# A change to a kernel

A Trainium2 kernel in Tile for eight cores. Each change is traced through the code before it is run; then its result is given, and at the end why.

## The inputs

From the reference program:

~~~python
kernel_name = 'mk_seq_postln_d1_jaxref_r8_02c4b4'
_drawn_inputs = setup_float32
def setup_float32(seed: int=0):
    np.random.seed(seed)
    _w = jnp.asarray
    def _L0_attn_setup():
        import jax, jax.numpy as jnp
        import numpy as np
        DIM = 128
        HEADS = 16
        DIM_HEAD = DIM // HEADS
        LATENT = DIM // 4
        SCALE = DIM_HEAD ** (-0.5)
        key = jax.random.key(0)
        ks = jax.random.split(key, 8)
        B, S = (2, 256)
        init = lambda k, shape, fan_in: jax.random.normal(k, shape, jnp.float32) * fan_in ** (-0.5)
        return {'x': jax.random.normal(ks[0], (B, S, DIM), jnp.float32), 'Wq': init(ks[1], (DIM, DIM), DIM), 'bq': jnp.zeros((DIM,), jnp.float32), 'Wl': init(ks[2], (DIM, LATENT), DIM), 'bl': jnp.zeros((LATENT,), jnp.float32), 'Wk': init(ks[3], (LATENT, DIM), LATENT), 'bk': jnp.zeros((DIM,), jnp.float32), 'Wv': init(ks[4], (LATENT, DIM), LATENT), 'bv': jnp.zeros((DIM,), jnp.float32), 'Wo': init(ks[5], (DIM, DIM), DIM), 'bo': jnp.zeros((DIM,), jnp.float32)}
    _L0_attn_in = _L0_attn_setup()
    def _L0_ffn_setup():
        import jax, jax.numpy as jnp
        import numpy as np
        B, L, H, E, FF, C = (4, 256, 128, 8, 512, 2)
        key = jax.random.key(0)
        ks = jax.random.split(key, 6)
        s = 0.02
        return {'x': jax.random.normal(ks[0], (B, L, H), dtype=jnp.float32), 'Wg': jax.random.normal(ks[1], (H, E), dtype=jnp.float32) * s, 'W1': jax.random.normal(ks[2], (E, H, FF), dtype=jnp.float32) * s, 'b1': jnp.zeros((E, FF), dtype=jnp.float32), 'W2': jax.random.normal(ks[3], (E, FF, H), dtype=jnp.float32) * s, 'b2': jnp.zeros((E, H), dtype=jnp.float32)}
    _L0_ffn_in = _L0_ffn_setup()
    _d = {'L0_attn_x': _L0_attn_in['x'], 'L0_attn_Wq': _L0_attn_in['Wq'], 'L0_attn_bq': _L0_attn_in['bq'], 'L0_attn_Wl': _L0_attn_in['Wl'], 'L0_attn_bl': _L0_attn_in['bl'], 'L0_attn_Wk': _L0_attn_in['Wk'], 'L0_attn_bk': _L0_attn_in['bk'], 'L0_attn_Wv': _L0_attn_in['Wv'], 'L0_attn_bv': _L0_attn_in['bv'], 'L0_attn_Wo': _L0_attn_in['Wo'], 'L0_attn_bo': _L0_attn_in['bo'], 'L0_ffn_Wg': _L0_ffn_in['Wg'], 'L0_ffn_W1': _L0_ffn_in['W1'], 'L0_ffn_b1': _L0_ffn_in['b1'], 'L0_ffn_W2': _L0_ffn_in['W2'], 'L0_ffn_b2': _L0_ffn_in['b2']}
    _x0 = _d['L0_attn_x']
    _d['L0_attn_x'] = jax.random.normal(jax.random.fold_in(jax.random.key(0), 1), (16, 256, 128), dtype=_x0.dtype)
    del _x0
    return _d
def setup_float32(seed=0):
    import zlib
    import numpy as np
    out = dict(_drawn_inputs(seed))
    spreads = {'L0_attn_bq': (0.0, 0.436),
     'L0_attn_bl': (0.0, 0.1),
     'L0_attn_bk': (0.0, 0.8),
     'L0_attn_bv': (0.0, 0.1),
     'L0_attn_bo': (0.0, 0.1),
     'L0_ffn_b1': (0.0, 0.427),
     'L0_ffn_b2': (0.0, 0.1)}
    factors = {}
    for name, (base, spread) in spreads.items():
        noise = np.random.default_rng([zlib.crc32(name.encode()), seed]).standard_normal(out[name].shape)
        drawn = base * np.exp(spread * noise) if base else spread * noise
        out[name] = jnp.asarray(drawn.astype(out[name].dtype))
    for name, factor in factors.items():
        out[name] = (out[name] * factor).astype(out[name].dtype)
    return out
def setup_inputs():
    return {k: jnp.asarray(v).astype(jnp.bfloat16) for k, v in setup_float32(0).items()}
~~~

## The kernel

This version passes the check below. Lines that stand in the diff are not repeated here, as marked.

~~~python
import numpy as np
import ml_dtypes
import concourse.bass as bass
from concourse import mybir
BF16 = mybir.dt.bfloat16
FP16 = mybir.dt.float16
F32 = mybir.dt.float32
# ... lines 8 to 13 stand in the diff
LAT = 32
E = 8
FF = 512
K_SEL = 1024
# ... lines 18 to 24 stand in the diff
def _consts():
    p = np.arange(128)
    ident = np.eye(128, dtype=np.float32)
    cbf = ident.astype(ml_dtypes.bfloat16)
    cols = []
    for v in range(4):
        cols.append(((p % 32) // 8 == v).astype(np.float32))
    c = p % NCAND
    for i in range(NITER):
        cols.append(2.0 * (c + 1) / 17.0 ** (i + 1))
    for i in range(NITER):
        cols.append(np.full(128, 2.0 / 17.0 ** (i + 1)))
    cf = np.stack(cols, axis=1).astype(np.float32)
    cf = np.concatenate([cf, ident], axis=1).astype(np.float32)
    c16 = (p[:, None] % NCAND == np.arange(NCAND)[None, :]).astype(np.float16)
    return cbf, np.ascontiguousarray(cf), c16
def kernel(tc, ins, outs):
    nc = tc.nc
    out = outs[0]
    x_d = ins["L0_attn_x"]
    cbf_np, cf_np, c16_np = _consts()
    cbf_d = nc.inline_tensor(cbf_np, name="k_cbf")
    cf_d = nc.inline_tensor(cf_np, name="k_cf")
# ... lines 48 to 54 stand in the diff
        o_mine = wp.tile([128, 4, 128], BF16, name="o_mine")
        o_all = wp.tile([128, 8, 512], BF16, name="o_all")
# ... lines 57 to 102 stand in the diff
                nc.sync.dma_start(out=w1[:, es, :], in_=W1[es].rearrange("e h f -> h e f"))
                nc.sync.dma_start(out=w10[:, es, :],
                                  in_=W1[es, 0:1, :].rearrange("e h f -> h e f").broadcast_to([128, 4, FF]))
            for g in range(2):
# ... lines 107 to 311 stand in the diff
        for r in range(4):
            (nc.sync if r % 2 == 0 else nc.scalar).dma_start(out=ov[:, 2 * r:2 * r + 2], in_=oa[:, 2 * r:2 * r + 2])
~~~

## The check

Each version is built for the chip and then run in the instruction-level simulator with its race detector on. The run must end, and the outputs must be finite and agree with the reference within bounds. A version can fail by a data race, a semaphore race, a deadlock, NaN or inf, wrong values, a read of memory that it has not written, or a refusal by the build. The simulator fills memory that was never written with NaN and refuses most reads of bytes that still belong to an earlier tile. Tile gives a tile its slot at its first write; tiles of one tag take their slots in the order in which the code first writes them, while other ready work may be reordered; a deadlock over slots is found when the kernel is built. The race detector takes semaphore waits and drains, with what follows from them, as order. Queue order serves between TensorE's matmuls and transposes, except in the row-tile case below; on another engine it does not order a compute instruction's write after an earlier compute instruction's read, whatever the distance. It also counts as data races, when nothing orders them, two engines on one PSUM bank and 32-partition quadrant, reads included; two matmuls from different row tiles of one tiling mode into one bank and quadrant; and two Pool instructions in which different Q7 cores both read or both write the same 16 partitions, the cores being counted from each operand's start partition. A wait on an engine's compute instruction covers its earlier compute instructions. Most reads of SBUF or PSUM bytes last written under another tensor's name are refused, padding included.

## Change 1, to the kernel above

~~~diff
--- before.py
+++ after.py
@@ -8,6 +8,7 @@
 ALU = mybir.AluOpType
 ACTF = mybir.ActivationFunctionType
 AX = mybir.AxisListType
+ET = mybir.EngineType
 DIM = 128
 NH = 16
 DH = 8
@@ -18,7 +19,7 @@
 EPS = 1e-5
 SCALE = DH ** -0.5
 NCAND = 16
-NITER = 7
+NITER = 6
 GROUPS = [list(range(8))]
 def input_shard_spec():
     return {"L0_attn_x": (("core_a", "core_b", "hbm"), None, None)}
@@ -48,7 +49,8 @@
     c16_d = nc.inline_tensor(c16_np, name="k_c16")
     NCF = cf_np.shape[1]
     with tc.sbuf_pool(name="w", bufs=1) as wp, tc.sbuf_pool(name="work", bufs=4) as kp, \
-            tc.psum_pool(name="big", bufs=3) as bigp, tc.psum_pool(name="small", bufs=2) as smp:
+            tc.psum_pool(name="big", bufs=3) as bigp, tc.psum_pool(name="small", bufs=1) as smp, \
+            tc.manual_schedule(engines={ET.PE, ET.Activation, ET.DVE, ET.Pool, ET.SP}):
         a2a_in = wp.tile([128, 512], F32, name="a2a_in")
         a2a_out = wp.tile([128, 512], F32, name="a2a_out")
         tau_all = wp.tile([1, 8, 1], F32, name="tau_all")
@@ -57,46 +59,52 @@
         with tc.collective(replica_groups=GROUPS, shared_outs=[a2a_out[:], tau_all[:], o_all[:]], sems=3) as cc:
             s_a2a, s_tau, s_out = cc.sems
             x_sb = wp.tile([128, 4, 128], BF16, name="x_sb")
-            for b in range(2):
-                nc.sync.dma_start(out=x_sb[:, 2 * b:2 * b + 2, :], in_=x_d[b].rearrange("(p i) d -> p i d", i=2))
             cbf = wp.tile([128, 128], BF16, name="cbf")
-            nc.scalar.dma_start(out=cbf[:], in_=cbf_d[:, :])
             ident = cbf[:, 0:128]
             wl = wp.tile([128, LAT], BF16, name="wl")
-            nc.scalar.dma_start(out=wl[:], in_=ins["L0_attn_Wl"][:, :])
             wq = wp.tile([128, 128], BF16, name="wq")
+            wk = wp.tile([LAT + 1, 128], BF16, name="wk")
+            wv = wp.tile([LAT + 1, 128], BF16, name="wv")
+            bl = wp.tile([1, LAT], BF16, name="bl")
+            bq = wp.tile([1, 128], BF16, name="bq")
+            bo = wp.tile([1, 128], BF16, name="bo")
+            wo = wp.tile([128, 128], BF16, name="wo")
+            cf = wp.tile([128, NCF], F32, name="cf")
+            m16 = wp.tile([128, NCAND], FP16, name="m16")
+            wg = wp.tile([128, E], BF16, name="wg")
+            wg0 = wp.tile([128, E], BF16, name="wg0")
+            w1 = wp.tile([128, E, FF], BF16, name="w1")
+            w10 = wp.tile([128, E, FF], BF16, name="w10")
+            w2 = wp.tile([128, E, 4, 128], BF16, name="w2")
+            b2b = wp.tile([128, E, 128], BF16, name="b2b")
+            dum = wp.tile([1, 8], F32, name="dum")
+            ones_row = wp.tile([1, 256], BF16, name="ones_row")
+            nc.vector.memset(dum[:], 0.0)
+            nc.vector.memset(ones_row[:], 1.0)
+            def xload(eng, b):
+                eng.dma_start(out=x_sb[:, 2 * b:2 * b + 2, :], in_=x_d[b].rearrange("(p i) d -> p i d", i=2))
+            xload(nc.sync, 0)
+            nc.scalar.dma_start(out=cbf[:], in_=cbf_d[:, :])
+            nc.sync.dma_start(out=wl[:], in_=ins["L0_attn_Wl"][:, :])
             nc.scalar.dma_start(out=wq[:], in_=ins["L0_attn_Wq"][:, :])
-            wk = wp.tile([LAT + 1, 128], BF16, name="wk")
             nc.sync.dma_start(out=wk[0:LAT, :], in_=ins["L0_attn_Wk"][:, :])
-            nc.sync.dma_start(out=wk[LAT:LAT + 1, :], in_=ins["L0_attn_bk"][:].unsqueeze(0))
-            wv = wp.tile([LAT + 1, 128], BF16, name="wv")
-            nc.sync.dma_start(out=wv[0:LAT, :], in_=ins["L0_attn_Wv"][:, :])
-            nc.sync.dma_start(out=wv[LAT:LAT + 1, :], in_=ins["L0_attn_bv"][:].unsqueeze(0))
-            bq = wp.tile([128, 1], BF16, name="bq")
-            nc.gpsimd.dma_start(out=bq[:], in_=ins["L0_attn_bq"][:].unsqueeze(1))
-            bl = wp.tile([LAT, 1], BF16, name="bl")
-            nc.gpsimd.dma_start(out=bl[:], in_=ins["L0_attn_bl"][:].unsqueeze(1))
-            cf = wp.tile([128, NCF], F32, name="cf")
-            nc.gpsimd.dma_start(out=cf[:], in_=cf_d[:, :])
+            nc.sync.dma_start(out=cf[:], in_=cf_d[:, :])
+            nc.scalar.dma_start(out=wv[0:LAT, :], in_=ins["L0_attn_Wv"][:, :])
+            xload(nc.sync, 1)
+            nc.gpsimd.dma_start(out=bl[:], in_=ins["L0_attn_bl"][:].unsqueeze(0))
+            nc.gpsimd.dma_start(out=bq[:], in_=ins["L0_attn_bq"][:].unsqueeze(0))
+            nc.gpsimd.dma_start(out=wk[LAT:LAT + 1, :], in_=ins["L0_attn_bk"][:].unsqueeze(0))
+            nc.gpsimd.dma_start(out=wv[LAT:LAT + 1, :], in_=ins["L0_attn_bv"][:].unsqueeze(0))
             vmask = cf[:, 0:4]
             offc = cf[:, 4:4 + NITER]
             stepc = cf[:, 4 + NITER:4 + 2 * NITER]
             identf = cf[:, 4 + 2 * NITER:4 + 2 * NITER + 128]
-            wo = wp.tile([128, 128], BF16, name="wo")
-            nc.gpsimd.dma_start(out=wo[:], in_=ins["L0_attn_Wo"][:, :])
-            bo = wp.tile([1, 128], BF16, name="bo")
-            nc.gpsimd.dma_start(out=bo[:], in_=ins["L0_attn_bo"][:].unsqueeze(0))
-            m16 = wp.tile([128, NCAND], FP16, name="m16")
-            nc.gpsimd.dma_start(out=m16[:], in_=c16_d[:, :])
-            wg = wp.tile([128, E], BF16, name="wg")
-            nc.gpsimd.dma_start(out=wg[:], in_=ins["L0_ffn_Wg"][:, :])
-            wg0 = wp.tile([128, E], BF16, name="wg0")
-            nc.gpsimd.dma_start(out=wg0[:], in_=ins["L0_ffn_Wg"][0:1, :].partition_broadcast(128).squeeze(1)
-                                if False else ins["L0_ffn_Wg"][0:1, :].broadcast_to([128, E]))
-            w1 = wp.tile([128, E, FF], BF16, name="w1")
-            w10 = wp.tile([128, E, FF], BF16, name="w10")
-            w2 = wp.tile([128, E, 4, 128], BF16, name="w2")
-            b2b = wp.tile([128, E, 128], BF16, name="b2b")
+            nc.scalar.activation(dum[:], dum[:], ACTF.Exp)
+            nc.sync.dma_start(out=wo[:], in_=ins["L0_attn_Wo"][:, :])
+            nc.sync.dma_start(out=bo[:], in_=ins["L0_attn_bo"][:].unsqueeze(0))
+            nc.sync.dma_start(out=m16[:], in_=c16_d[:, :])
+            nc.sync.dma_start(out=wg[:], in_=ins["L0_ffn_Wg"][:, :])
+            nc.sync.dma_start(out=wg0[:], in_=ins["L0_ffn_Wg"][0:1, :].broadcast_to([128, E]))
             W1 = ins["L0_ffn_W1"]
             for g in range(2):
                 es = slice(4 * g, 4 * g + 4)
@@ -107,205 +115,388 @@
                 es = slice(4 * g, 4 * g + 4)
                 nc.sync.dma_start(out=w2[:, es], in_=ins["L0_ffn_W2"][es].rearrange("e (c p) h -> p e c h", p=128))
             nc.sync.dma_start(out=b2b[:], in_=ins["L0_ffn_b2"][:, :].unsqueeze(0).broadcast_to([128, E, 128]))
-            ones_row = wp.tile([1, 128], BF16, name="ones_row")
-            nc.vector.memset(ones_row[:], 1.0)
             ones_f = wp.tile([1, 128], F32, name="ones_f")
+            mhalf = wp.tile([128, 4], F32, name="mhalf")
+            half = wp.tile([128, 1], F32, name="half")
+            onesb = wp.tile([128, 128], BF16, name="onesb")
+            latT = wp.tile([LAT + 1, 512], BF16, name="latT")
+            vaug = wp.tile([128, 4, NH, DH + 1], BF16, name="vaug")
+            ht = wp.tile([128, 4, 128], BF16, name="ht")
+            nc.vector.memset(latT[LAT:LAT + 1, :], 1.0)
+            nc.vector.memset(vaug[:], 1.0)
+            nc.vector.memset(ht[:, :, 0:1], 1.0)
             nc.vector.memset(ones_f[:], 1.0)
-            mhalf = wp.tile([128, 4], F32, name="mhalf")
             nc.vector.memset(mhalf[:], -0.5)
-            half = wp.tile([128, 1], F32, name="half")
             nc.vector.memset(half[:], 0.5)
-            latT = wp.tile([LAT + 1, 512], BF16, name="latT")
-            nc.vector.memset(latT[LAT:LAT + 1, :], 1.0)
-            vaug = wp.tile([128, 4, NH, DH + 1], BF16, name="vaug")
-            nc.vector.memset(vaug[:], 1.0)
+            nc.vector.memset(onesb[:], 1.0)
             xT = wp.tile([128, 512], BF16, name="xT")
-            t_ps = smp.tile([128, 512], BF16, name="t_ps", tag="sm")
-            for t in range(4):
-                nc.tensor.transpose(t_ps[:, t * 128:(t + 1) * 128], x_sb[:, t, :], ident)
-            nc.vector.tensor_copy(xT[:], t_ps[:])
-            lat_ps = smp.tile([LAT, 512], F32, name="lat_ps", tag="sm")
-            nc.tensor.matmul(lat_ps[:], lhsT=wl[:], rhs=xT[:], start=True, stop=True)
-            nc.scalar.activation(latT[0:LAT, :], lat_ps[:], ACTF.Identity, bias=bl[:])
-            pr = bigp.tile([128, 2, 512], F32, name="pr", tag="bg")
-            nc.tensor.matmul(pr[:, 0, :], lhsT=wq[:], rhs=xT[:], start=True, stop=True)
-            nc.tensor.matmul(pr[:, 1, :], lhsT=wk[:], rhs=latT[:], start=True, stop=True)
             qT = wp.tile([128, 512], BF16, name="qT")
-            nc.scalar.activation(qT[:], pr[:, 0, :], ACTF.Identity, bias=bq[:])
             kT = wp.tile([128, 512], BF16, name="kT")
-            nc.vector.tensor_copy(kT[:], pr[:, 1, :])
             qm = wp.tile([128, 2, 4, 256], BF16, name="qm")
-            for b in range(2):
-                for v in range(4):
-                    nc.vector.tensor_scalar(qm[:, b, v, :], qT[:, b * 256:(b + 1) * 256], vmask[:, v:v + 1], None,
-                                            op0=ALU.mult)
-            v_ps = smp.tile([128, 4, 128], F32, name="v_ps", tag="sm")
-            for t in range(4):
-                nc.tensor.matmul(v_ps[:, t, :], lhsT=latT[:, t * 128:(t + 1) * 128], rhs=wv[:], start=True, stop=True)
-            nc.vector.tensor_copy(vaug[:, :, :, 0:DH], v_ps[:].rearrange("p t (h d) -> p t h d", h=NH))
-            wgp = wp.tile([128, E], BF16, name="wgp")
-            nc.vector.tensor_sub(wgp[:], wg[:], wg0[:])
-            wgr = wp.tile([128, E, NCAND], BF16, name="wgr")
-            nc.vector.tensor_copy(wgr[:], wgp[:].unsqueeze(2).broadcast_to([128, E, NCAND]))
-            w1p = wp.tile([128, E, FF], BF16, name="w1p")
-            for g in range(2):
-                es = slice(4 * g, 4 * g + 4)
-                nc.vector.tensor_sub(w1p[:, es, :], w1[:, es, :], w10[:, es, :])
-            nc.gpsimd.dma_start(out=w1p[0:1, :, :], in_=ins["L0_ffn_b1"][:, :].unsqueeze(0))
-            sq = wp.tile([128, E], BF16, name="sq")
-            nc.vector.tensor_mul(sq[:], wg[:], wg[:])
-            onesb = wp.tile([128, 128], BF16, name="onesb")
-            nc.vector.memset(onesb[:], 1.0)
-            nrm_ps = smp.tile([128, E], F32, name="nrm_ps", tag="sm")
-            nc.tensor.matmul(nrm_ps[:], lhsT=onesb[:], rhs=sq[:], start=True, stop=True)
-            bnd2 = wp.tile([128, 1], F32, name="bnd2")
-            nc.vector.tensor_reduce(bnd2[:], nrm_ps[:], axis=AX.X, op=ALU.max)
-            nc.vector.tensor_scalar(bnd2[:], bnd2[:], 128.0 * 1.05, 1e-12, op0=ALU.mult, op1=ALU.add)
-            bnd = wp.tile([128, 1], F32, name="bnd")
-            nc.gpsimd.tensor_tensor(bnd[:], bnd2[:], half[:], op=ALU.pow)
-            off = wp.tile([128, NITER], F32, name="off")
-            nc.vector.tensor_scalar(off[:], offc, bnd[:], None, op0=ALU.mult)
-            step = wp.tile([128, NITER], F32, name="step")
-            nc.vector.tensor_scalar(step[:], stepc, bnd[:], None, op0=ALU.mult)
-            def layernorm(src, n, dsts, tag):
-                st = kp.tile([128, n, 6], F32, name="st" + tag)
-                mv = kp.tile([128, n, 2], F32, name="mv" + tag)
-                for i in range(n):
-                    nc.vector.bn_stats(st[:, i, :], src[:, i, :])
-                    nc.vector.bn_aggr(mv[:, i, :], st[:, i, :])
-                ve = kp.tile([128, n], F32, name="ve" + tag)
-                nc.vector.tensor_scalar(ve[:], mv[:, :, 1], EPS, None, op0=ALU.add)
-                rs = kp.tile([128, n], F32, name="rs" + tag)
-                nc.gpsimd.tensor_tensor(rs[:], ve[:], mhalf[:, 0:n], op=ALU.pow)
-                for i in range(n):
-                    for d in dsts:
-                        nc.vector.tensor_scalar(d(i), src[:, i, :], mv[:, i, 0:1], rs[:, i:i + 1],
-                                                op0=ALU.subtract, op1=ALU.mult)
             h_sb = wp.tile([128, 4, 128], BF16, name="h_sb")
-            ht = wp.tile([128, 4, 128], BF16, name="ht")
             hT = wp.tile([128, 4, 128], BF16, name="hT")
-            for b in range(2):
-                pv = smp.tile([128, 2, NH, DH + 1], F32, name="pv", tag="sm")
-                first = True
-                for jb in range(2):
-                    blk = 2 * b + jb
-                    for rp in range(2):
-                        for vp in range(2):
-                            s_ps = bigp.tile([128, 2, 2, 256], F32, name="s_ps", tag="bg")
-                            for ri in range(2):
-                                r = 2 * rp + ri
-                                rows = slice(32 * r, 32 * r + 32)
-                                nc.tensor.matmul(s_ps[:, ri], lhsT=kT[rows, blk * 128:(blk + 1) * 128],
-                                                 rhs=qm[rows, b, 2 * vp:2 * vp + 2, :], start=True, stop=True)
-                            pt = kp.tile([128, 2, 2, 256], BF16, name="pt")
-                            nc.scalar.activation(pt[:], s_ps[:], ACTF.Exp, scale=SCALE)
-                            for ri in range(2):
-                                for vi in range(2):
-                                    h = 4 * (2 * rp + ri) + 2 * vp + vi
-                                    for ib in range(2):
-                                        nc.tensor.matmul(pv[:, ib, h, :], lhsT=pt[:, ri, vi, ib * 128:(ib + 1) * 128],
-                                                         rhs=vaug[:, blk, h, :], start=first, stop=(jb == 1),
-                                                         skip_group_check=True)
-                                        first = False
+            def tok(b):
+                return slice(b * 256, (b + 1) * 256)
+            def proj_x(b, tag):
+                t_ps = smp.tile([128, 256], BF16, name="t_ps", tag=tag)
+                for i in range(2):
+                    nc.tensor.transpose(t_ps[:, i * 128:(i + 1) * 128], x_sb[:, 2 * b + i, :], ident)
+                nc.vector.tensor_copy(xT[:, tok(b)], t_ps[:])
+            def proj_lat(b, tag, eng):
+                lat_ps = smp.tile([LAT, 256], F32, name="lat_ps", tag=tag)
+                nc.tensor.matmul(lat_ps[:], lhsT=wl[:], rhs=xT[:, tok(b)], start=True, stop=False)
+                nc.tensor.matmul(lat_ps[:], lhsT=bl[:], rhs=ones_row[:], start=False, stop=True)
+                if eng is nc.scalar:
+                    nc.scalar.copy(latT[0:LAT, tok(b)], lat_ps[:])
+                else:
+                    nc.vector.tensor_copy(latT[0:LAT, tok(b)], lat_ps[:])
+            def proj_q(b, dst, eng):
+                nc.tensor.matmul(dst, lhsT=wq[:], rhs=xT[:, tok(b)], start=True, stop=False)
+                nc.tensor.matmul(dst, lhsT=bq[:], rhs=ones_row[:], start=False, stop=True)
+                if eng is nc.scalar:
+                    nc.scalar.copy(qT[:, tok(b)], dst)
+                else:
+                    nc.vector.tensor_copy(qT[:, tok(b)], dst)
+            def proj_k(b, dst):
+                nc.tensor.matmul(dst, lhsT=wk[:], rhs=latT[:, tok(b)], start=True, stop=True)
+                nc.vector.tensor_copy(kT[:, tok(b)], dst)
+            def mask_q(b, v):
+                nc.vector.tensor_scalar(qm[:, b, v, :], qT[:, tok(b)], vmask[:, v:v + 1], None, op0=ALU.mult)
+            def proj_v(b, tag):
+                v_ps = smp.tile([128, 2, 128], F32, name="v_ps", tag=tag)
+                for i in range(2):
+                    t = 2 * b + i
+                    nc.tensor.matmul(v_ps[:, i, :], lhsT=latT[:, t * 128:(t + 1) * 128], rhs=wv[:],
+                                     start=True, stop=True)
+                nc.vector.tensor_copy(vaug[:, 2 * b:2 * b + 2, :, 0:DH],
+                                      v_ps[:].rearrange("p t (h d) -> p t h d", h=NH))
+            UNITS = [(b, jb, rp, vp) for b in range(2) for jb in range(2) for vp in range(2) for rp in range(2)]
+            s_tiles, p_tiles, pvs = {}, {}, {}
+            def scores(g):
+                b, jb, rp, vp = UNITS[g]
+                blk = 2 * b + jb
+                s_ps = bigp.tile([128, 2, 2, 256], F32, name="s_ps", tag="bg")
+                s_tiles[g] = s_ps
+                for ri in range(2):
+                    r = 2 * rp + ri
+                    rows = slice(32 * r, 32 * r + 32)
+                    nc.tensor.matmul(s_ps[:, ri], lhsT=kT[rows, blk * 128:(blk + 1) * 128],
+                                     rhs=qm[rows, b, 2 * vp:2 * vp + 2, :], start=True, stop=True)
+            def expo(g):
+                pt = kp.tile([128, 2, 2, 256], BF16, name="pt")
+                p_tiles[g] = pt
+                nc.scalar.activation(pt[:], s_tiles.pop(g)[:], ACTF.Exp, scale=SCALE)
+            def pvmul(g):
+                b, jb, rp, vp = UNITS[g]
+                blk = 2 * b + jb
+                first = g % 8 == 0
+                if first:
+                    pvs[b] = smp.tile([128, 2, NH, DH + 1], F32, name="pv", tag="B" if b == 0 else "A")
+                pv, pt = pvs[b], p_tiles.pop(g)
+                for ri in range(2):
+                    for vi in range(2):
+                        h = 4 * (2 * rp + ri) + 2 * vp + vi
+                        for ib in range(2):
+                            nc.tensor.matmul(pv[:, ib, h, :], lhsT=pt[:, ri, vi, ib * 128:(ib + 1) * 128],
+                                             rhs=vaug[:, blk, h, :], start=first, stop=(jb == 1),
+                                             skip_group_check=True)
+                            first = False
+            ats, ys, mvs, rss = {}, {}, {}, {}
+            def att_norm(b):
+                pv = pvs.pop(b)
                 rec = kp.tile([128, 2, NH], F32, name="rec")
                 nc.vector.reciprocal(rec[:], pv[:, :, :, DH])
                 at = kp.tile([128, 2, 128], BF16, name="at")
                 nc.vector.tensor_tensor(at[:].rearrange("p i (h d) -> p i h d", h=NH), pv[:, :, :, 0:DH],
                                         rec[:].unsqueeze(3).broadcast_to([128, 2, NH, DH]), op=ALU.mult)
-                aT_ps = smp.tile([128, 2, 128], BF16, name="aT_ps", tag="sm")
-                for i in range(2):
-                    nc.tensor.transpose(aT_ps[:, i, :], at[:, i, :], ident)
+                ats[b] = at
+            def att_T(b, tag):
+                aT_ps = smp.tile([128, 2, 128], BF16, name="aT_ps", tag=tag)
+                for i in range(2):
+                    nc.tensor.transpose(aT_ps[:, i, :], ats[b][:, i, :], ident)
                 aT = kp.tile([128, 2, 128], BF16, name="aT")
                 nc.vector.tensor_copy(aT[:], aT_ps[:])
-                y_ps = smp.tile([128, 2, 128], F32, name="y_ps", tag="sm")
-                for i in range(2):
-                    nc.tensor.matmul(y_ps[:, i, :], lhsT=aT[:, i, :], rhs=wo[:], start=True, stop=False)
-                    nc.tensor.matmul(y_ps[:, i, :], lhsT=ones_row[:], rhs=bo[:], start=False, stop=False)
-                    nc.tensor.matmul(y_ps[:, i, :], lhsT=ident, rhs=x_sb[:, 2 * b + i, :], start=False, stop=True)
-                layernorm(y_ps, 2, [lambda i: h_sb[:, 2 * b + i, :]], "a")
-                nc.vector.tensor_copy(ht[:, 2 * b:2 * b + 2, :], h_sb[:, 2 * b:2 * b + 2, :])
-                nc.vector.memset(ht[:, 2 * b:2 * b + 2, 0:1], 1.0)
-                hT_ps = smp.tile([128, 2, 128], BF16, name="hT_ps", tag="sm")
+                ats[b] = aT
+            def att_out(b, tag):
+                y_ps = smp.tile([128, 2, 128], F32, name="y_ps", tag=tag)
+                ys[b] = y_ps
+                aT = ats.pop(b)
+                for i in range(2):
+                    nc.tensor.matmul(y_ps[:, i, :], lhsT=ident, rhs=x_sb[:, 2 * b + i, :], start=True, stop=False)
+                    nc.tensor.matmul(y_ps[:, i, :], lhsT=ones_row[:, 0:128], rhs=bo[:], start=False, stop=False)
+                    nc.tensor.matmul(y_ps[:, i, :], lhsT=aT[:, i, :], rhs=wo[:], start=False, stop=True)
+            def ln_stats(src, key):
+                st = kp.tile([128, 2, 6], F32, name="st")
+                mv = kp.tile([128, 2, 2], F32, name="mv")
+                for i in range(2):
+                    nc.vector.bn_stats(st[:, i, :], src[:, i, :])
+                for i in range(2):
+                    nc.vector.bn_aggr(mv[:, i, :], st[:, i, :])
+                ve = kp.tile([128, 2], F32, name="ve")
+                nc.vector.tensor_scalar(ve[:], mv[:, :, 1], EPS, None, op0=ALU.add)
+                rs = kp.tile([128, 2], F32, name="rs")
+                nc.gpsimd.tensor_tensor(rs[:], ve[:], mhalf[:, 0:2], op=ALU.pow)
+                mvs[key], rss[key] = mv, rs
+            def att_ln(b):
+                ln_stats(ys[b], b)
+            def att_ht(b):
+                for i in range(2):
+                    nc.vector.tensor_scalar(ht[:, 2 * b + i, 1:128], ys[b][:, i, 1:128], mvs[b][:, i, 0:1],
+                                            rss[b][:, i:i + 1], op0=ALU.subtract, op1=ALU.mult)
+            def att_h(b):
+                for i in range(2):
+                    nc.vector.tensor_scalar(h_sb[:, 2 * b + i, :], ys[b][:, i, :], mvs[b][:, i, 0:1],
+                                            rss[b][:, i:i + 1], op0=ALU.subtract, op1=ALU.mult)
+            def ht_T(b, tag):
+                hT_ps = smp.tile([128, 2, 128], BF16, name="hT_ps", tag=tag)
                 for i in range(2):
                     nc.tensor.transpose(hT_ps[:, i, :], ht[:, 2 * b + i, :], ident)
                 nc.vector.tensor_copy(hT[:, 2 * b:2 * b + 2, :], hT_ps[:])
             hTf = hT[:].rearrange("p t k -> p (t k)")
-            l_ps = smp.tile([128, 512], F32, name="l_ps", tag="sm")
-            nc.tensor.matmul(l_ps[:], lhsT=wgr[:].rearrange("p e c -> p (e c)"), rhs=hTf, start=True, stop=True)
-            nc.vector.tensor_copy(a2a_in[:], l_ps[:])
-            inc = cc.remote_dma_broadcast_einops(a2a_out[:], a2a_in[:], remote_sem=s_a2a,
-                                                 rearrange="R (S c) f -> S (R c) f")
-            cc.wait_inc(s_a2a, inc, acquire=[a2a_out[:]])
-            lt_ps = smp.tile([128, 4, 128], F32, name="lt_ps", tag="sm")
-            for t in range(4):
-                nc.tensor.transpose(lt_ps[:, t, :], a2a_in[:, t * 128:(t + 1) * 128], identf)
+            def logits(b, tag):
+                l_ps = smp.tile([128, 256], F32, name="l_ps", tag=tag)
+                nc.tensor.matmul(l_ps[:], lhsT=wgr[:].rearrange("p e c -> p (e c)"), rhs=hTf[:, tok(b)],
+                                 start=True, stop=True)
+                nc.vector.tensor_copy(a2a_in[:, tok(b)], l_ps[:])
             lt = wp.tile([128, 4, E], F32, name="lt")
-            nc.vector.tensor_copy(lt[:], lt_ps[:].rearrange("p t (e c) -> p t e c", c=NCAND)[:, :, :, 0])
-            sg = wp.tile([128, 4, E], F32, name="sg")
-            nc.scalar.activation(sg[:], lt[:], ACTF.Tanh, scale=0.5)
-            nc.vector.tensor_scalar(sg[:], sg[:], 0.5, 0.5, op0=ALU.mult, op1=ALU.add)
-            lo = kp.tile([128, 1], F32, name="lo")
-            nc.vector.tensor_scalar(lo[:], bnd[:], -1.0, None, op0=ALU.mult)
-            cand = kp.tile([128, 1], F32, name="cand")
-            nc.vector.tensor_add(cand[:], lo[:], off[:, 0:1])
+            def logits_T(b, tag):
+                lt_ps = smp.tile([128, 2, E], F32, name="lt_ps", tag=tag)
+                for i in range(2):
+                    t = 2 * b + i
+                    nc.tensor.matmul(lt_ps[:, i, :], lhsT=a2a_in[:, t * 128:(t + 1) * 128],
+                                     rhs=identf.rearrange("p (e c) -> p e c", c=NCAND)[:, :, 0],
+                                     start=True, stop=True)
+                nc.vector.tensor_copy(lt[:, 2 * b:2 * b + 2, :], lt_ps[:])
+            wgp = wp.tile([128, E], BF16, name="wgp")
+            wgr = wp.tile([128, E, NCAND], BF16, name="wgr")
+            w1p = wp.tile([128, E, FF], BF16, name="w1p")
+            sq = wp.tile([128, E], BF16, name="sq")
+            bnd2 = wp.tile([128, 1], F32, name="bnd2")
+            bnd = wp.tile([128, 1], F32, name="bnd")
+            off = wp.tile([128, NITER], F32, name="off")
+            step = wp.tile([128, NITER], F32, name="step")
+            def prep_gate(tag):
+                nc.vector.tensor_sub(wgp[:], wg[:], wg0[:])
+                nc.vector.tensor_copy(wgr[:], wgp[:].unsqueeze(2).broadcast_to([128, E, NCAND]))
+                nc.vector.tensor_mul(sq[:], wg[:], wg[:])
+                nrm_ps = smp.tile([128, E], F32, name="nrm_ps", tag=tag)
+                nc.tensor.matmul(nrm_ps[:], lhsT=onesb[:], rhs=sq[:], start=True, stop=True)
+                nc.vector.tensor_reduce(bnd2[:], nrm_ps[:], axis=AX.X, op=ALU.max)
+                nc.vector.tensor_scalar(bnd2[:], bnd2[:], 128.0 * 1.05, 1e-12, op0=ALU.mult, op1=ALU.add)
+                nc.gpsimd.tensor_tensor(bnd[:], bnd2[:], half[:], op=ALU.pow)
+                nc.vector.tensor_scalar(off[:], offc, bnd[:], None, op0=ALU.mult)
+                nc.vector.tensor_scalar(step[:], stepc, bnd[:], None, op0=ALU.mult)
+            def prep_w1(e):
+                nc.vector.tensor_sub(w1p[:, e, :], w1[:, e, :], w10[:, e, :])
+            FU = [(b, e) for b in range(2) for e in range(E)]
+            u_tiles, h_tiles = {}, {}
+            ysb = wp.tile([128, E, 4, 128], BF16, name="ysb")
+            def ffn1(f):
+                b, e = FU[f]
+                u_ps = bigp.tile([128, 4, 256], F32, name="u_ps", tag="bg")
+                u_tiles[f] = u_ps
+                for c in range(4):
+                    nc.tensor.matmul(u_ps[:, c, :], lhsT=w1p[:, e, c * 128:(c + 1) * 128], rhs=hTf[:, tok(b)],
+                                     start=True, stop=True)
+            def gelu(f):
+                hid = kp.tile([128, 4, 256], BF16, name="hid")
+                h_tiles[f] = hid
+                nc.scalar.activation(hid[:], u_tiles.pop(f)[:], ACTF.Gelu)
+            y2s = {}
+            def ffn2(f, tag):
+                b, e = FU[f]
+                hid = h_tiles.pop(f)
+                y2 = smp.tile([128, 2, 128], F32, name="y2", tag=tag)
+                y2s[f] = y2
+                for i in range(2):
+                    for c in range(4):
+                        nc.tensor.matmul(y2[:, i, :], lhsT=hid[:, c, i * 128:(i + 1) * 128], rhs=w2[:, e, c, :],
+                                         start=(c == 0), stop=(c == 3))
+            def ffn_ev(f):
+                b, e = FU[f]
+                nc.vector.tensor_tensor(ysb[:, e, 2 * b:2 * b + 2, :], y2s.pop(f)[:],
+                                        b2b[:, e, :].unsqueeze(1).broadcast_to([128, 2, 128]), op=ALU.add)
             cmp = wp.tile([128, 512], FP16, name="cmp")
-            for it in range(NITER):
+            srch = {}
+            def search_init():
+                lo = kp.tile([128, 1], F32, name="lo")
+                nc.vector.tensor_scalar(lo[:], bnd[:], -1.0, None, op0=ALU.mult)
+                cand = kp.tile([128, 1], F32, name="cand")
+                nc.vector.tensor_add(cand[:], lo[:], off[:, 0:1])
+                srch["lo"], srch["cand"] = lo, cand
+            def search_count(it):
                 cnt = kp.tile([128, 1], FP16, name="cnt")
                 with nc.allow_low_precision(reason="counts up to 512 are exact in fp16"):
-                    nc.vector.tensor_scalar(cmp[:], a2a_out[:], cand[:], 0.0, op0=ALU.is_ge, op1=ALU.add,
+                    nc.vector.tensor_scalar(cmp[:], a2a_out[:], srch["cand"][:], 0.0, op0=ALU.is_ge, op1=ALU.add,
                                             accum_out=cnt[:])
-                n_ps = smp.tile([128, NCAND], F32, name="n_ps", tag="sm")
+                n_ps = smp.tile([128, NCAND], F32, name="n_ps", tag="A")
                 nc.tensor.matmul(n_ps[:], lhsT=cnt[:].broadcast_to([128, 128]), rhs=m16[:], start=True, stop=True)
+                srch["n"] = n_ps
+                if it + 1 < NITER:
+                    base = kp.tile([128, 1], F32, name="base")
+                    nc.vector.tensor_add(base[:], srch["lo"][:], off[:, it + 1:it + 2])
+                    srch["base"] = base
+            def search_update(it):
                 ge = kp.tile([128, NCAND], F32, name="ge")
                 nn = kp.tile([128, 1], F32, name="nn")
-                nc.vector.tensor_scalar(ge[:], n_ps[:], float(K_SEL) - 0.5, 0.0, op0=ALU.is_ge, op1=ALU.add,
+                nc.vector.tensor_scalar(ge[:], srch["n"][:], float(K_SEL) - 0.5, 0.0, op0=ALU.is_ge, op1=ALU.add,
                                         accum_out=nn[:])
-                nlo = kp.tile([128, 1], F32, name="lo")
-                nc.vector.scalar_tensor_tensor(nlo[:], nn[:], step[:, it:it + 1], lo[:], op0=ALU.mult, op1=ALU.add)
-                lo = nlo
                 if it + 1 < NITER:
                     cand = kp.tile([128, 1], F32, name="cand")
-                    nc.vector.tensor_add(cand[:], lo[:], off[:, it + 1:it + 2])
-            tau_m = wp.tile([1, 1], F32, name="tau_m")
-            nc.vector.tensor_copy(tau_m[:], lo[0:1, :])
-            inc = cc.remote_dma_broadcast_einops(tau_all[:], tau_m[:], remote_sem=s_tau, repeat="R p f -> S p R f")
-            cc.wait_inc(s_tau, inc, acquire=[tau_all[:]])
-            ysb = wp.tile([128, E, 4, 128], BF16, name="ysb")
-            for e in range(E):
-                hid = kp.tile([128, 4, 512], BF16, name="hid")
-                for cp in range(2):
-                    u_ps = bigp.tile([128, 2, 512], F32, name="u_ps", tag="bg")
-                    for ci in range(2):
-                        c = 2 * cp + ci
-                        nc.tensor.matmul(u_ps[:, ci, :], lhsT=w1p[:, e, c * 128:(c + 1) * 128], rhs=hTf,
-                                         start=True, stop=True)
-                    nc.scalar.activation(hid[:, 2 * cp:2 * cp + 2, :], u_ps[:], ACTF.Gelu)
-                y2 = smp.tile([128, 4, 128], F32, name="y2", tag="sm")
-                for t in range(4):
-                    for c in range(4):
-                        nc.tensor.matmul(y2[:, t, :], lhsT=hid[:, c, t * 128:(t + 1) * 128], rhs=w2[:, e, c, :],
-                                         start=(c == 0), stop=(c == 3))
-                nc.vector.tensor_tensor(ysb[:, e], y2[:], b2b[:, e, :].unsqueeze(1).broadcast_to([128, 4, 128]),
-                                        op=ALU.add)
-            tb_ps = smp.tile([128, E], F32, name="tb_ps", tag="sm")
-            nc.tensor.matmul(tb_ps[:], lhsT=ones_f[:], rhs=tau_all[:].rearrange("p r f -> p (r f)"),
-                             start=True, stop=True)
-            gm = wp.tile([128, 4, E], F32, name="gm")
-            nc.vector.tensor_tensor(gm[:], lt[:], tb_ps[:].unsqueeze(1).broadcast_to([128, 4, E]), op=ALU.is_ge)
-            gb = wp.tile([128, 4, E], BF16, name="gb")
-            nc.vector.tensor_tensor(gb[:], gm[:], sg[:], op=ALU.mult)
-            z_ps = smp.tile([128, 4, 128], F32, name="z_ps", tag="sm")
-            for t in range(4):
-                dg = kp.tile([128, E, 128], BF16, name="dg")
-                nc.vector.tensor_tensor(dg[:], ident.unsqueeze(1).broadcast_to([128, E, 128]),
-                                        gb[:, t, :].unsqueeze(2).broadcast_to([128, E, 128]), op=ALU.mult)
-                nc.tensor.matmul(z_ps[:, t, :], lhsT=ident, rhs=h_sb[:, t, :], start=True, stop=False)
-                for e in range(E):
-                    nc.tensor.matmul(z_ps[:, t, :], lhsT=dg[:, e, :], rhs=ysb[:, e, t, :], start=False,
-                                     stop=(e == E - 1))
-            layernorm(z_ps, 4, [lambda i: o_mine[:, i, :]], "f")
+                    nc.vector.scalar_tensor_tensor(cand[:], nn[:], step[:, it:it + 1], srch["base"][:],
+                                                   op0=ALU.mult, op1=ALU.add)
+                    srch["cand"] = cand
+                nlo = kp.tile([128, 1], F32, name="lo")
+                nc.vector.scalar_tensor_tensor(nlo[:], nn[:], step[:, it:it + 1], srch["lo"][:],
+                                               op0=ALU.mult, op1=ALU.add)
+                srch["lo"] = nlo
+            def search_send():
+                inc = cc.remote_dma_broadcast_einops(tau_all[:], srch["lo"][0:1, :], remote_sem=s_tau,
+                                                     repeat="R p f -> S p R f")
+                cc.wait_inc(s_tau, inc, acquire=[tau_all[:]])
+            sg = wp.tile([128, 4, E], F32, name="sg")
+            gb = wp.tile([128, 4, E], F32, name="gb")
+            zs = {}
+            def gates():
+                tb_ps = smp.tile([128, E], F32, name="tb_ps", tag="A")
+                nc.tensor.matmul(tb_ps[:], lhsT=ones_f[:], rhs=tau_all[:].rearrange("p r f -> p (r f)"),
+                                 start=True, stop=True)
+                gm = wp.tile([128, 4, E], F32, name="gm")
+                nc.vector.tensor_tensor(gm[:], lt[:], tb_ps[:].unsqueeze(1).broadcast_to([128, 4, E]), op=ALU.is_ge)
+                nc.vector.tensor_tensor(gb[:], gm[:], sg[:], op=ALU.mult)
+            def gate_sig():
+                nc.scalar.activation(sg[:], lt[:], ACTF.Tanh, scale=0.5)
+                nc.vector.tensor_scalar(sg[:], sg[:], 0.5, 0.5, op0=ALU.mult, op1=ALU.add)
+            dgs = {}
+            def diag(b, eng):
+                for i in range(2):
+                    t = 2 * b + i
+                    dg = kp.tile([128, E, 128], BF16, name="dg")
+                    dgs[t] = dg
+                    for e in range(E):
+                        if e < 6:
+                            nc.vector.tensor_scalar(dg[:, e, :], ident, gb[:, t, e:e + 1], None, op0=ALU.mult)
+                        else:
+                            nc.scalar.activation(dg[:, e, :], ident, ACTF.Copy, scale=gb[:, t, e:e + 1])
+            def combine(b, tag):
+                z_ps = smp.tile([128, 2, 128], F32, name="z_ps", tag=tag)
+                zs[b] = z_ps
+                for i in range(2):
+                    t = 2 * b + i
+                    nc.tensor.matmul(z_ps[:, i, :], lhsT=ident, rhs=h_sb[:, t, :], start=True, stop=False)
+                    for e in range(E):
+                        nc.tensor.matmul(z_ps[:, i, :], lhsT=dgs[t][:, e, :], rhs=ysb[:, e, t, :], start=False,
+                                         stop=(e == E - 1))
+            def final(b):
+                z = zs[b]
+                ln_stats(z, 2 + b)
+                for i in range(2):
+                    nc.vector.tensor_scalar(o_mine[:, 2 * b + i, :], z[:, i, :], mvs[2 + b][:, i, 0:1],
+                                            rss[2 + b][:, i:i + 1], op0=ALU.subtract, op1=ALU.mult)
+            proj_x(0, "A")
+            qk0 = bigp.tile([128, 2, 512], F32, name="qk0", tag="bg")
+            proj_lat(0, "B", nc.vector)
+            proj_q(0, qk0[:, 0, 0:256], nc.scalar)
+            proj_k(0, qk0[:, 1, 0:256])
+            mask_q(0, 0)
+            mask_q(0, 1)
+            scores(0)
+            scores(1)
+            mask_q(0, 2)
+            mask_q(0, 3)
+            proj_v(0, "A")
+            def prep1(g):
+                if g == 0:
+                    proj_x(1, "A")
+                elif g == 1:
+                    proj_lat(1, "A", nc.vector)
+                elif g == 2:
+                    qk1 = smp.tile([128, 2, 256], F32, name="qk1", tag="A")
+                    proj_q(1, qk1[:, 0, :], nc.vector)
+                    proj_k(1, qk1[:, 1, :])
+                elif g == 3:
+                    for v in range(4):
+                        mask_q(1, v)
+                    proj_v(1, "A")
+                elif g == 4:
+                    prep_gate("A")
+                elif g == 8:
+                    att_norm(0)
+                    for e in range(2):
+                        prep_w1(e)
+                elif g == 9:
+                    att_T(0, "B")
+                elif g == 10:
+                    att_out(0, "B")
+                    att_ln(0)
+                    prep_w1(2)
+                    prep_w1(3)
+                    att_ht(0)
+                    att_h(0)
+                elif g == 13:
+                    ht_T(0, "B")
+                elif g == 14:
+                    logits(0, "B")
+                    for e in range(4, E):
+                        prep_w1(e)
+                elif g == 15:
+                    logits_T(0, "B")
+            for g in range(16):
+                expo(g)
+                if g + 2 < 16:
+                    scores(g + 2)
+                if g < 15:
+                    pvmul(g)
+                prep1(g)
+                if g == 3:
+                    pass
+            nc.gpsimd.dma_start(out=w1p[0:1, :, :], in_=ins["L0_ffn_b1"][:, :].unsqueeze(0))
+            ffn1(0)
+            pvmul(15)
+            att_norm(1)
+            nc.scalar.activation(dum[:], dum[:], ACTF.Gelu)
+            ffn1(1)
+            att_T(1, "A")
+            def tail1(f):
+                if f == 0:
+                    att_out(1, "A")
+                    att_ln(1)
+                    att_ht(1)
+                elif f == 2:
+                    ht_T(1, "A")
+                    logits(1, "A")
+                    att_h(1)
+                    inc = cc.remote_dma_broadcast_einops(a2a_out[:], a2a_in[:], remote_sem=s_a2a,
+                                                         rearrange="R (S c) f -> S (R c) f")
+                    cc.wait_inc(s_a2a, inc, acquire=[a2a_out[:]])
+                elif f == 3:
+                    logits_T(1, "A")
+                    search_init()
+                elif f == 4:
+                    gate_sig()
+            for f in range(16):
+                gelu(f)
+                if f + 2 < 16:
+                    ffn1(f + 2)
+                tail1(f)
+                if 5 <= f < 5 + NITER:
+                    search_count(f - 5)
+                ffn2(f, "B")
+                ffn_ev(f)
+                if 5 <= f < 5 + NITER:
+                    search_update(f - 5)
+                if f == 4 + NITER:
+                    search_send()
+                if f == 14:
+                    gates()
+                    diag(0, None)
+                    combine(0, "A")
+            final(0)
+            diag(1, None)
+            combine(1, "B")
+            final(1)
             inc = cc.remote_dma_broadcast_einops(o_all[:], o_mine[:].rearrange("p t h -> p (t h)"), remote_sem=s_out,
-                                                 repeat="R p f -> S p (R f)" if False else "R p f -> S p R f")
+                                                 repeat="R p f -> S p R f")
             cc.wait_inc(s_out, inc, acquire=[o_all[:]])
         ov = out[:, :, :].rearrange("(r b) (p i) d -> p r b (i d)", r=8, b=2, i=2)
         oa = o_all[:].rearrange("p r (b f) -> p r b f", b=2)
~~~

### Trace

1. The diff, in order.
- `ET` is added and `NITER` goes from 7 to 6. `_consts` then gives `cf` 4 + 12 + 128 = 144 columns, sliced by `offc`, `stepc` and `identf`.
- The small PSUM pool goes to `bufs=1`, and `tc.manual_schedule` names PE, Activation, DVE, Pool and SP.
- Loads are reordered. `bl` and `bq` become rows, added through `ones_row` matmuls.
- Projections, scores, attention, FFN, search and combine become functions using PSUM tags "A", "B" and "bg".
- The driver loops `g` (16) and `f` (16) interleave them. `search_send` sends `lo` directly.

2. PSUM space. `bg` holds tiles of 1024 F32 per partition, 4 KiB or two banks, times 3 is six banks. Tags "A" and "B" have one slot each, one bank each. The largest small tile, `pv`, is 2·16·9·4 = 1152 bytes. The total is eight banks, which the Trainium skill's PSUM page gives as the count. It fits.

3. Constants and iterations. `NITER = 6` is used by `_consts`, by the slices, by `5 <= f < 5 + NITER` (f = 5 to 10) and by `f == 4 + NITER` (f = 10). The indices match. The last `step` is 2·bnd/17^6, about 8e-8·bnd, near F32 resolution. No wrong selection follows from these lines.

4. New operands.
- `bl` [1,32] against `ones_row` [1,256] gives [32,256], the shape of `lat_ps`.
- `bq` [1,128] gives [128,256].
- `identf` viewed as (e c) at c = 0 gives [128,8], so `lt_ps[:, i, :]` receives the eight chosen columns of a transposed block.
- The Copy activation takes a [128,1] F32 scale, which the ScalarE page allows as a pointer operand.

No shape disagrees.

5. First writes. `latT[LAT:LAT + 1, :]`, `vaug[:]` and `ht[:, :, 0:1]` are memset before use, and `att_ht` writes columns 1 to 127 only, so column 0 keeps 1.0. `w1p` is written whole by `prep_w1` (e = 0, 1 at g = 8; 2, 3 at g = 10; 4 to 7 at g = 14), then row 0 is overwritten by the `b1` DMA before `ffn1(0)`. Every byte has a writer ahead of its reader in code order.

6. The `bg` tag, three slots. The order is `qk0`, scores 0, scores 1, then `scores(2)` at g = 0. `qk0`'s readers are the copies in `proj_q` and `proj_k`, issued earlier. `scores(3)` at g = 1 takes the slot read by `expo(0)`, also earlier. At g = 13 `scores(15)` follows `expo(12)`. Then `ffn1(0)`, `ffn1(1)`, and `ffn1(2)` after `gelu(0)`: at that point scores 13 to 15 have all been read by `expo`. Each reuse has its readers earlier in code.

7. Tag "B", one slot. `lat_ps(0)` is copied before `pv` of b = 0 is first written at g = 0. `pv` collects through g = 7, and `att_norm(0)` reads it at g = 8, before `att_T(0, "B")` at g = 9. At g = 10 `att_out(0, "B")` writes `y_ps`; `att_ln(0)`, `att_ht(0)` and `att_h(0)` all read it at g = 10. `ht_T(0, "B")` comes at g = 13. So the last reader of `ys[0]` precedes the next B tile. The later chain `hT_ps`, `l_ps`, `lt_ps`, `y2` has each tile read directly after its write. Tag B is sound.

8. Tag "A", first half. `t_ps`, `v_ps`, `t_ps`, `lat_ps`, `qk1`, `v_ps` and `nrm_ps` are each read before the next is written. `pv` of b = 1 is first written by `pvmul(8)` and last by `pvmul(15)`, with no A tile between. `att_norm(1)` reads it, then `att_T(1, "A")`.

9. Tag "A", tail. At f = 0: `att_out(1, "A")` first-writes `y_ps` and stores it in `ys[1]`; `att_ln(1)` and `att_ht(1)` read it. At f = 1 `tail1` does nothing. At f = 2 the code is `ht_T(1, "A")`, `logits(1, "A")`, `att_h(1)`. Does `att_h(1)` still read the A slot after that slot has been claimed again? `att_h` reads `ys[b][:, i, :]`, and `ys[1]` is the same `y_ps`, tag "A". The b = 0 path had `att_h(0)` ahead of `ht_T(0, "B")`; here the order is reversed.

10. Following the wait by hand. `ht_T(1, "A")` creates `hT_ps`; its first write is the PE `nc.tensor.transpose(hT_ps[:, i, :], ...)`. With one slot, that write needs `y_ps` released, and the release needs every accessor of `y_ps` done, the two `tensor_scalar` of `att_h(1)` included. Those run on DVE. In DVE's code order before them stand `nc.vector.tensor_copy(hT[:, 2 * b:2 * b + 2, :], hT_ps[:])`, which waits on the transpose, and the `a2a_in` copy, which waits on the `logits` matmul behind it. So the transpose waits on `att_h(1)`, `att_h(1)` stands behind the copy, and the copy waits on the transpose.

11. Could DVE run `att_h(1)` ahead of the copy? `ET.DVE` and `ET.PE` are both in the `manual_schedule` list, which by its name and use keeps those engines in written order. The data inputs of `att_h(1)` (`ys[1]`, `mvs[1]`, `rss[1]`) are ready after f = 0, so only a scheduler free to reorder could lift it. The PSUM page calls VectorE's queue strict FIFO, so no reordering happens on the chip either. A second slot would have let `hT_ps` go elsewhere, but the pool has `bufs=1`, and tag "B" is a separate slot. The cycle closes.

12. Remaining places. The search tiles `n_ps` (f = 5 to 10) each have their reader `search_update` before the next A tile. `tb_ps` at f = 14 is read by `gm` before `combine(0, "A")`. `z_ps` of b = 1 takes B after `ffn_ev(15)`. `dg` uses four of four `kp` slots. `a2a_in` is sent after both halves are written, and `logits_T(1)` only reads it. None adds a fault.

13. Forecast. The cycle of steps 9 to 11 does not depend on timing: the A slot cannot pass from `y_ps` to `hT_ps` while the last reader of `y_ps` stands behind the reader of `hT_ps` on DVE. A slot cycle is found as the kernel is built, before any value is computed. The remaining doubt is whether the manual order binds DVE. A deadlock is expected.

Verdict before the run: it deadlocks (chance of passing: 6 in 100).

### Result

The version deadlocked.

~~~text
concourse.bass_interp.DeadlockException: Deadlock detected!
Tile hT_ps_590 (needed by I-591, InstMatmult from kernel.py::253) is waiting for a slot of tag 'A' of pool 'small' (bufs=1); all of that tag's slots are held by y_ps_537.
If the tiles on a line above must be live at the same time, raise bufs= for their tag or give some of them another tag.
Core 0, ins I-592, InstMatmult from kernel.py::253 deadlocked waiting for instruction I-591, InstMatmult from kernel.py::253 to start in instruction I-592
Core 0, ins I-593, InstTensorCopy from kernel.py::254 deadlocked waiting for instruction I-591, InstMatmult from kernel.py::253 to complete in instruction I-593
Core 0, ins I-593, InstTensorCopy from kernel.py::254 deadlocked waiting for instruction I-592, InstMatmult from kernel.py::253 to complete in instruction I-593
Core 0, ins I-595, InstMatmult from kernel.py::258 deadlocked waiting for instruction I-593, InstTensorCopy from kernel.py::254 to complete in instruction I-595
Core 0, ins I-595, InstMatmult from kernel.py::258 deadlocked waiting for instruction I-591, InstMatmult from kernel.py::253 to start in instruction I-595
Core 0, ins I-595, InstMatmult from kernel.py::258 deadlocked waiting for instruction I-592, InstMatmult from kernel.py::253 to start in instruction I-595
Core 0, ins I-596, InstTensorCopy from kernel.py::260 deadlocked waiting for instruction I-595, InstMatmult from kernel.py::258 to complete in instruction I-596
Core 0, ins I-596, InstTensorCopy from kernel.py::260 deadlocked waiting for instruction I-591, InstMatmult from kernel.py::253 to start in instruction I-596
Core 0, ins I-596, InstTensorCopy from kernel.py::260 deadlocked waiting for instruction I-593, InstTensorCopy from kernel.py::254 to start in instruction I-596
Core 0, ins I-597, InstTensorScalarPtr from kernel.py::248 deadlocked waiting for instruction I-596, InstTensorCopy from /
~~~

## Trying a fix

Steps 9 to 11 found it: hT_ps_590 (I-591) waits for the slot of y_ps_537, while `att_h(1)` (I-597, its line cut) follows copies I-593 and I-596. The repair tried here puts `att_h(1)` before `ht_T(1, "A")`, as for b = 0, keeping `bufs=1`.

~~~diff
--- before.py
+++ after.py
@@ -464,7 +464,7 @@
                     att_ht(1)
                 elif f == 2:
+                    att_h(1)
                     ht_T(1, "A")
                     logits(1, "A")
-                    att_h(1)
                     inc = cc.remote_dma_broadcast_einops(a2a_out[:], a2a_in[:], remote_sem=s_a2a,
                                                          rearrange="R (S c) f -> S (R c) f")
~~~

The two `att_h(1)` instructions need only `y_ps`, `mv` and `rs`, ready after f = 0, so the A slot is released before the transpose claims it. No space or count changes. The other A, B and `bg` handovers have their readers earlier in code. What remains is a fault hidden by the deadlock, in values with `NITER = 6` or in the sends; none shows in the printed code. Chance of passing: 85 in 100.

The patched version passed the check.

The run confirms that the A slot now passes on, with `bufs=1` and the manual schedule kept; the patched version was not run on a chip. The patch cures the fault. The `hT` copy and the `a2a_in` copy now stand behind `att_h(1)` on DVE. Calling `att_h(1)` right after `att_ht(1)` at `f == 0`, as for b = 0, is another place, untested.

## Why change 1 failed

The rule comes from the message and the code: a slot passes on only after the earlier tile's last reader, and under a fixed order that reader may not stand behind anything on its engine that waits on the new tile. Before the change, `layernorm(y_ps, ...)` finished every read of `y_ps` before `hT_ps` was written, the pool had `bufs=2`, and no `manual_schedule` fixed the order.

On a chip. The build stops while the instructions are being ordered, so no program exists and nothing reaches a chip.

The trace in hindsight. The forecast was right, by the real cause. Step 9 decided it by comparing the order of `att_h(1)` and `ht_T(1, "A")` with the b = 0 path; step 10 named the ring that the message prints.

One statement is false, without effect on the verdict: step 2 calls `pv` the largest small tile, but `qk1`, [128, 2, 256] in F32, takes 2048 bytes per partition. That is exactly one bank, so the total of eight banks stands.

Step 11 rested partly on a guess, that `manual_schedule` binds DVE "by its name and use"; the written order in which the message shows the DVE instructions waiting settles that doubt. Step 12's other uses of tag "A" agree with the pass of the patched version, which leaves them unchanged.

To carry over. Under a fixed schedule, above all when a pool drops to one slot per tag, list every reader of each tile, and check that none of them stands on its engine behind anything that waits, directly or through other instructions, on the tile that needs its slot.
